# A change to a kernel

A Trainium2 kernel in raw Bass. Each change is traced through the code before it is run; then its result is given, and at the end why.

## The inputs

From the reference program:

~~~python
kernel_name = 'mk_gnn_preln_d1_gnn_r8_5bf8d1'
_drawn_inputs = setup_inputs
def setup_inputs(seed: int=0):
    np.random.seed(seed)
    _w = jnp.asarray
    def _rec_inputs():
        import jax
        import jax.numpy as jnp
        _gk = jax.random.key(seed)
        x = -0.000202 + 1 * jax.random.normal(jax.random.fold_in(_gk, 1), (12500, 128), jnp.float32)
        src = jax.random.randint(jax.random.fold_in(_gk, 2), (400000,), 0, 12500, jnp.int32)
        dst = jnp.minimum((12500 * jax.random.uniform(jax.random.fold_in(_gk, 3), (400000,)) ** 2.0).astype(jnp.int32), 99999)
        _o = jnp.argsort(dst, stable=True)
        src = src[_o]
        dst = dst[_o]
        edge_attr_64 = 0.000155561 + 1.00019 * jax.random.normal(jax.random.fold_in(_gk, 11), (400000, 64), jnp.float32)
        return (x, src, dst, edge_attr_64)
    x, src, dst, edge_attr_64 = _rec_inputs()
    def _L0_gnn_setup():
        import jax, jax.numpy as jnp
        import numpy as np
        N_NODES, N_EDGES = (6250, 75000)
        NODE_DIM, EDGE_DIM = (128, 64)
        H, HD = (4, 32)
        key = jax.random.key(seed)
        k = jax.random.split(key, 6)
        node_features = jax.random.normal(k[0], (N_NODES, NODE_DIM), jnp.float32)
        edge_indices = jax.random.randint(k[1], (2, N_EDGES), 0, N_NODES, jnp.int32)
        edge_features = jax.random.normal(k[2], (N_EDGES, EDGE_DIM), jnp.float32)
        W_node = jax.random.normal(k[3], (H * HD, NODE_DIM), jnp.float32) / np.sqrt(NODE_DIM).astype(np.float32)
        W_edge = jax.random.normal(k[4], (H * HD, EDGE_DIM), jnp.float32) / np.sqrt(EDGE_DIM).astype(np.float32)
        a = jax.random.normal(k[5], (H, 3 * HD), jnp.float32)
        return {'node_features': node_features, 'edge_indices': edge_indices, 'edge_features': edge_features, 'W_node': W_node, 'W_edge': W_edge, 'a': a}
    _L0_gnn_all = _L0_gnn_setup()
    _L0_gnn_in = {k: v for k, v in _L0_gnn_all.items() if k in ('W_node', 'W_edge', 'a')}
    del _L0_gnn_all
    return {'x': x, 'src': src, 'dst': dst, 'edge_attr_64': edge_attr_64, 'L0_gnn_W_node': _L0_gnn_in['W_node'], 'L0_gnn_W_edge': _L0_gnn_in['W_edge'], 'L0_gnn_a': _L0_gnn_in['a']}
def setup_inputs(seed=0):
    import zlib
    import numpy as np
    out = dict(_drawn_inputs(seed))
    spreads = {}
    factors = {}
    for name, (base, spread) in spreads.items():
        noise = np.random.default_rng([zlib.crc32(name.encode()), seed]).standard_normal(out[name].shape)
        drawn = base * np.exp(spread * noise) if base else spread * noise
        out[name] = jnp.asarray(drawn.astype(out[name].dtype))
    for name, factor in factors.items():
        out[name] = (out[name] * factor).astype(out[name].dtype)
    return out
~~~

## The kernel

This version passes the check below. Parts that the changes do not touch are left out, as marked.

~~~python
from contextlib import ExitStack
import concourse.bass as bass
from concourse import mybir
F32 = mybir.dt.float32
BF16 = mybir.dt.bfloat16
I32 = mybir.dt.int32
ALU = mybir.AluOpType
ACT = mybir.ActivationFunctionType
AX_X = mybir.AxisListType.X
P = 128
CHUNK = 25
SLOTS = CHUNK + 1
GROUP = 7
OUT_GROUP = 14
EPS = 1e-5
SLOPE = 0.2
ZERO_PARTS = 10
def gnn_kernel(nc, x, src, dst_runs, dst, heads, run_edges, feats, w_node, w_node_t, w_edge, a_cols, out):
    E, N, D = dst.shape[0] * dst.shape[1], out.shape[0], out.shape[1]
    H = 4
    HD = D // H
    FE = w_edge.shape[1]
    RUN = E // P
    T = RUN // CHUNK
    PAIRS = SLOTS // 2
    KT = N // P
    HW = HD + 1
    W = H * HW
    RW = W + H
    HEADS, HEAD = dst.shape
    QT = HEADS // P
    NG, NO = KT // GROUP, KT // OUT_GROUP
    assert HEADS == QT * P and RUN == T * CHUNK and T % 2 == 1 and N == KT * P and KT % (2 * GROUP) == 0
    table = nc.dram_tensor("table", (N, W), F32).ap()
    tgt_table = nc.dram_tensor("tgt_table", (N, H), F32).ap()
    first_edge = nc.dram_tensor("first_edge", (N, 1), I32).ap()
    seeds = nc.dram_tensor("seeds", (E + N, H), F32).ap()
    running = nc.dram_tensor("running", (E + P, RW), F32).ap()
# ... lines 39 to 41 left out
    seeds_v = seeds[0:E, :].rearrange("(p c) h -> p (c h)", p=P)
# ... lines 43 to 45 left out
    with ExitStack() as ctx:
        def sb(name, shape, dt=F32):
            return ctx.enter_context(nc.sbuf_tensor(name, shape, dt))
        def sem(name):
            return ctx.enter_context(nc.semaphore(name))
        wn = sb("wn", [P, D])
        we2 = sb("we2", [P, 2, FE])
        ac = sb("ac", [P, 3])
        ab = sb("ab", [P, 3, H])
        wc = sb("wc", [P, RW])
        wscore = sb("wscore", [P, 2, H])
        ident = sb("ident", [P, P])
        ones = sb("ones", [P, P])
        node_i = sb("node_i", [P, KT + 1], I32)
        node_id = sb("node_id", [P, KT + 1])
        group_i = sb("group_i", [P, GROUP, P], I32)
        group_id = sb("group_id", [P, GROUP, P])
# ... lines 63 to 70 left out
        half_id = sb("half_id", [P, KT])
# ... lines 72 to 91 left out
        re_i = sb("re_i", [P, 5], I32)
        re = sb("re", [P, 5])
        cont = sb("cont", [P, 1])
        tail_id = sb("tail_id", [P, 1])
        bt = sb("bt", [P, 4])
        rep = sb("rep", [P, 1])
        diag = sb("diag", [P, H, P])
        same = sb("same", [P, P])
        tail_next_i = sb("tail_next_i", [P, 1], I32)
# ... lines 101 to 127 left out
        zeros = terms[:, :, :, :].rearrange("p h w s -> p (h w s)")[:, 0:RUN * H // ZERO_PARTS]
        x_all = [rows[:, :, :, :].rearrange("p b c w -> p (b c w)")[:, 0:KT * D // 2],
                 fade_w[:, :, :, :, :].rearrange("p b h w s -> p (b h w s)")[:, 0:KT * D // 2]]
        def as_groups(buffer, width):
            return buffer[:, 0:2 * OUT_GROUP * width].rearrange("p (b k w) -> p b k w", b=2, k=OUT_GROUP)
# ... lines 133 to 138 left out
        run_spare_i = sb("run_spare_i", [P, 1], I32)
        run_spare = sb("run_spare", [P, 1])
# ... lines 141 to 147 left out
        banks = ctx.enter_context(nc.psum_tensor("banks", [P, 8, 512], F32))
        def pair(name):
            return [sem(f"{name}{b}") for b in range(2)]
        heads_in, weights_in, edges_in = sem("heads_in"), sem("weights_in"), sem("edges_in")
        zeros_set, seeds_zeroed = sem("zeros_set"), sem("seeds_zeroed")
        node_iota, ident_zero, ident_set, ones_set, ids_ready = sem("node_iota"), sem("ident_zero"), sem("ident_set"), sem("ones_set"), sem("ids_ready")
        cleared, spread_a, vectors, weights_ready = sem("cleared"), sem("spread_a"), sem("vectors"), sem("weights_ready")
        assert ZERO_PARTS < NG
        X_PARTS = [(0, 1), (1, KT // GROUP // 2)]
        x_part = [pair(f"x_part{n}_") for n in range(len(X_PARTS))]
        shifted, held = sem("shifted"), sem("held")
        located, pool_past, dve_past = sem("located"), sem("pool_past"), sem("dve_past")
        heads_moved, compared, pieces_summed, piece_ready, probe_in, probed = sem("heads_moved"), sem("compared"), sem("pieces_summed"), sem("piece_ready"), pair("probe_in"), sem("probed")
        x_stats, x_aggr, x_var, x_dev, x_rstd, x_normed = sem("x_stats"), sem("x_aggr"), sem("x_var"), sem("x_dev"), sem("x_rstd"), sem("x_normed")
        transposed, ht_ready, projected, tab_ready, table_out, tgt_kept = pair("transposed"), sem("ht_ready"), sem("projected"), sem("tab_ready"), pair("table_out"), sem("tgt_kept")
        tgt_out, node_step, nodes_placed, first_out = sem("tgt_out"), sem("node_step"), sem("nodes_placed"), sem("first_out")
        edge_step, tail_diag, tail_spread, same_ready, tail_ready, tail_end_in, tail_step = (
            sem("edge_step"), sem("tail_diag"), sem("tail_spread"), sem("same_ready"), sem("tail_ready"), sem("tail_end_in"), sem("tail_step"))
# ... lines 166 to 178 left out
            sem("last_staged"), pair("fin_in"), pair("xg_in"), sem("fin_step"), sem("fin_exp_in"), sem("fin_exp"), sem("fin_free"),
            sem("y_ready"), pair("y_out"))
        block = ctx.enter_context(nc.Block())
        def at_least(eng, s, value):
            if not (isinstance(value, int) and value <= 0):
                eng.wait_ge(s, value)
        def pairwise(eng, n, step, lagging=None, lag=1):
            def both(t, b, before):
                step(t, b, before)
                if lagging and not (isinstance(t, int) and t < lag):
                    if lag == 1:
                        lagging(t - 1, 1 - b, before if b else before - 1)
                    else:
                        lagging(t - 2, b, before - 1)
            peeled = 2 + n % 2
            for t in range(peeled):
                both(t, t % 2, t // 2)
            with eng.Fori(0, (n - peeled) // 2) as j:
                for i in range(2):
                    both(peeled + 2 * j + i, (peeled + i) % 2, (peeled + i) // 2 + j)
            if lagging:
                for t in range(n - lag, n):
                    lagging(t, t % 2, t // 2)
        assert NG % 2 == 0 and NO % 2 == 1
        @block.sync
        def _(sp):
            sp.dma_start(heads_i[:, :], heads).then_inc(heads_in, 16)
            sp.dma_start(wn[:, :], w_node).then_inc(weights_in, 16)
            sp.dma_start(wc[:, 0:W].rearrange("p (h w) -> p h w", h=H)[:, :, 0:HD],
                         w_node_t.rearrange("p (h w) -> p h w", h=H)).then_inc(weights_in, 16)
            for half in range(2):
                sp.dma_start(we2[:, half, :], w_edge).then_inc(weights_in, 16)
            sp.dma_start(ac[:, :], a_cols).then_inc(weights_in, 16)
            sp.dma_start(re_i[:, :], run_edges).then_inc(edges_in, 16)
            x_pairs = x_v.rearrange("p (a b n) -> p b a n", b=2, n=GROUP * D)
            x_to = [x_all[b].rearrange("p (a n) -> p a n", n=GROUP * D) for b in range(2)]
            for n, (i, j) in enumerate(X_PARTS):
                for b in range(2):
                    sp.dma_start(x_to[b][:, i:j, :], x_pairs[:, b, i:j, :]).then_inc(x_part[n][b], 16)
            def load_inputs(t, b):
                sp.dma_start(src_c[:, b, :], src[:, bass.ds(t * CHUNK, CHUNK)]).then_inc(src_in[b], 16)
                sp.dma_start(dst_c[:, b, :], dst_runs[:, bass.ds(t * CHUNK, SLOTS)]).then_inc(dstc_in[b], 16)
                sp.dma_start(feat_c[:, b, :, :].rearrange("p i e -> p (i e)"), feats[bass.ds(t * P, P), :]).then_inc(feat_in[b], 16)
            for b in range(2):
                load_inputs(b, b)
            sp.wait_ge(zeros_set, 1)
            with sp.Fori(0, ZERO_PARTS) as j:
                sp.wait_ge(piece_ready, j + (NG - ZERO_PARTS))
                sp.dma_start(seeds_v[:, bass.ds(j * (RUN * H // ZERO_PARTS), RUN * H // ZERO_PARTS)], zeros).then_inc(seeds_zeroed, 16)
            sp.wait_ge(tgt_kept, NG)
            sp.dma_start(tgt_table_v, tgt_all[:, :, :].rearrange("p k h -> p (k h)")).then_inc(tgt_out, 16)
            sp.wait_ge(located, 1)
            sp.dma_start(fe[0:P - 1, KT:KT + 1], fe[1:P, 0:1]).then_inc(shifted, 16)
            sp.wait_ge(nodes_placed, 1)
            sp.dma_start(first_edge_v, fe_i[:, :]).then_inc(first_out, 16)
            sp.wait_ge(run_seed_in, 16)
            for b in range(2):
                sp.wait_ge(seed_out[b], 16 * GROUP * NG // 2)
            sp.dma_start(seeds_v[:, 0:H], run_seed[:, :]).then_inc(seeds_ready, 16)
            sp.wait_ge(seeds_ready, 16)
            def store_running(t, b, before):
                sp.wait_ge(dump_ready, t + 1)
                sp.dma_start(running_v[:, bass.ds(t * (CHUNK * RW), CHUNK * RW)],
                             dump[:, b, :, :].rearrange("p c w -> p (c w)")).then_inc(dumped[b], 16)
            def load_chunk(t, b, before):
                at_least(sp, terms_ready, t - 1)
                if not isinstance(t, int) or t >= 2:
                    load_inputs(t, b)
                sp.dma_start(seed_c[:, b, :, :], seeds_v[:, bass.ds(t * (CHUNK * H), CHUNK * H)].rearrange("p (c h) -> p c h", h=H)).then_inc(seed_in[b], 16)
            pairwise(sp, T, load_chunk, store_running, lag=2)
            def load_x_again(g, b, before):
                at_least(sp, y_ready, g - 1)
                sp.dma_start(x_g[:, b, :, :], x_v[:, bass.ds(g * (OUT_GROUP * D), OUT_GROUP * D)].rearrange("p (k d) -> p k d", k=OUT_GROUP)).then_inc(xg_in[b], 16)
            def store_y(g, b, before):
                sp.wait_ge(y_ready, g + 1)
                sp.dma_start(out_v[:, bass.ds(g * (OUT_GROUP * D), OUT_GROUP * D)], y_g[:, b, :, :].rearrange("p k d -> p (k d)")).then_inc(y_out[b], 16)
            sp.wait_ge(terms_ready, T)
            pairwise(sp, NO, load_x_again, store_y, lag=2)
            sp.wait_ge(y_out[0], 16 * ((NO + 1) // 2))
            sp.wait_ge(y_out[1], 16 * (NO // 2))
        @block.gpsimd
        def _(pool):
            def gather(to, rows_of, idx):
                return pool.indirect_dma_start(to, None, rows_of, bass.IndirectOffsetOnAxis(ap=idx, axis=0))
            def scatter(rows_of, idx, values):
                return pool.indirect_dma_start(rows_of, bass.IndirectOffsetOnAxis(ap=idx, axis=0), values, None)
            pool.iota(node_i[:, :], pattern=[[1, KT + 1]], base=0, channel_multiplier=KT).then_inc(node_iota, 1)
            pool.iota(group_i[:, :, :], pattern=[[1, GROUP], [KT, P]], base=0, channel_multiplier=0).then_inc(node_iota, 1)
            pool.iota(run_spare_i[:, :], pattern=[[0, 1]], base=E, channel_multiplier=1).then_inc(node_iota, 1)
            pool.memset(ident[:, :], 0.0).then_inc(ident_zero, 1)
            pool.memset(ones[:, :], 1.0).then_inc(ones_set, 1)
            pool.wait_ge(ident_zero, 1)
            pool.affine_select(out=ident[:, :], in_=ident[:, :], compare_op=ALU.not_equal, fill=1.0, base=0,
                               pattern=[[-1, P]], channel_multiplier=1).then_inc(ident_set, 1)
            pool.memset(zeros, 0.0).then_inc(zeros_set, 1)
            def probe(s, b, before):
                at_least(pool, probed, GROUP * (s - 1))
                pool.wait_ge(piece_ready, s + 1)
                pool.sem_inc(pool_past, 1)
                for i in range(GROUP):
                    gather(probe_rows[b][:, i, :], dst, piece_i[:, b, i:i + 1]).then_inc(probe_in[b], 16)
            pairwise(pool, NG, probe)
            def place_seeds():
                pool.wait_ge(edges_in, 16)
                pool.wait_ge(tgt_out, 16)
                gather(run_seed[:, :], tgt_table, re_i[:, 0:1]).then_inc(run_seed_in, 16)
                pool.wait_ge(seeds_zeroed, 16 * ZERO_PARTS)
                def scatter_seeds(g, b, before):
                    pool.wait_ge(staged, 2 * g + 2)
                    pool.sem_inc(pool_past, 1)
                    for i in range(GROUP):
                        scatter(seeds, seed_idx[:, b, i:i + 1], seed_val[:, b, i, :]).then_inc(seed_out[b], 16)
                pairwise(pool, NG, scatter_seeds)
                pool.wait_ge(first_out, 16)
                pool.wait_ge(tail_ready, 1)
                gather(tail_end_i[:, :], first_edge, tail_next_i[:, :]).then_inc(tail_end_in, 16)
            for b in range(2):
                pool.wait_ge(table_out[b], 16 * NG // 2)
            def gather_chunk(t, b, before):
                pool.wait_ge(src_in[b], 16 * (before + 1))
                pool.sem_inc(pool_past, 1)
                for c in range(CHUNK):
                    gather(rows[:, b, c, :], table, src_c[:, b, c:c + 1]).then_inc(rows_in[b], 16)
            def gather_and_seed(t, b, before):
                gather_chunk(t, b, before)
                if isinstance(t, int) and t == 0:
                    place_seeds()
# ... lines 306 to 313 left out
            def gather_last(g, b, before):
                pool.wait_ge(last_staged, g + 1)
                at_least(pool, y_ready, g - 1)
                pool.sem_inc(pool_past, 1)
                for i in range(OUT_GROUP):
                    gather(fin_rows[:, b, i, :], running[0:E, :], last_idx[:, b, i:i + 1]).then_inc(fin_in[b], 16)
            pairwise(pool, NO, gather_last)
        @block.tensor
        def _(pe):
            pe.wait_ge(weights_in, 16 * 5)
            pe.wait_ge(spread_a, H)
            pe.matmul(banks[:, 7, 0:2 * H], wn[:, :], ab[:, 0:2, :].rearrange("p j h -> p (j h)"), start=True, stop=True).then_inc(vectors, 1)
            pe.matmul(banks[:, 7, 2 * H:3 * H], we2[:, :, :].rearrange("p a f -> p (a f)"), ab[:, 2, :], start=True, stop=True).then_inc(vectors, 1)
            pe.wait_ge(tail_diag, 1)
            pe.wait_ge(ones_set, 1)
            pe.matmul(banks[:, 6, 0:P], ones[:, :], diag[:, 0, :], start=True, stop=True).then_inc(tail_spread, 1)
            pe.wait_ge(ident_set, 1)
            pe.wait_ge(weights_ready, 3)
            pe.wait_ge(same_ready, 1)
            def sum_pieces(g, b, before):
                pe.wait_ge(compared, g + 1)
                at_least(pe, piece_ready, g)
                for i in range(GROUP):
                    for q in range(QT):
                        last = pe.matmul(banks[:, 7, i:i + 1], past[:, q, i, :], ones_b[:, :], start=(q == 0), stop=(q == QT - 1))
                last.then_inc(pieces_summed, 1)
            def project(g, b, before):
                pe.wait_ge(x_normed, g + 1)
                at_least(pe, ht_ready, 2 * g)
                for i in range(GROUP):
                    last = pe.transpose(banks[:, 2 * b + i // 4, (i % 4) * P:(i % 4 + 1) * P], xn[:, b, i, :], ident[:, :])
                last.then_inc(transposed[b], 1)
                pe.wait_ge(ht_ready, 2 * g + 2)
                at_least(pe, tab_ready, g)
                for i in range(GROUP):
                    last = pe.matmul(banks[:, 4 + i // 3, (i % 3) * RW:(i % 3 + 1) * RW], ht[:, i * P:(i + 1) * P], wc[:, :],
                                     start=True, stop=True)
                last.then_inc(projected, 1)
            pairwise(pe, NG, sum_pieces, project)
            pe.wait_ge(tab_ready, NG)
            def score_chunk(t, b, before):
                pe.wait_ge(feat_in[b], 16 * (before + 1))
                for i in range(PAIRS):
                    last = pe.matmul(banks[:, b, i * 2 * H:(i + 1) * 2 * H], feat_c[:, b, i, :],
                                     wscore[:, :, :].rearrange("p a h -> p (a h)"), start=True, stop=True)
                last.then_inc(scores_ready, 1)
            pairwise(pe, T, score_chunk)
            pe.wait_ge(gmax_diag, 1)
            pe.matmul(banks[:, 2, :], ones[:, :], diag[:, :, :].rearrange("p h q -> p (h q)"), start=True, stop=True).then_inc(gmax_spread, 1)
            pe.wait_ge(tail_scaled, 1)
            pe.matmul(banks[:, 3, 0:W], same[:, :], tail_s[:, :, :].rearrange("p h w -> p (h w)"), start=True, stop=True).then_inc(tail_sums, 1)
        @block.scalar
        def _(act):
            def count_piece(s, b, before):
                act.wait_ge(probe_in[b], 16 * GROUP * (before + 1))
                for i in range(GROUP):
                    at_least(act, probed, s * GROUP + i - 1)
                    act.activation(signs[:, (b + i) % 2, :], probe_rows[b][:, i, :], ACT.Sign, bias=half_id[:, bass.ds(s * GROUP + i, 1)], scale=-1.0,
                                   accum_out=below[:, bass.ds(s * GROUP + i, 1)]).then_inc(probed, 1)
            def deviation(g, b, before):
                act.wait_ge(x_var, g + 1)
                at_least(act, x_rstd, g - 1)
                act.activation(dev[:, b, :], var[:, :], ACT.Sqrt).then_inc(x_dev, 1)
            def relu(g, b, before):
                act.wait_ge(transposed[b], before + 1)
                at_least(act, projected, g)
                flat = banks[:, 2 * b:2 * b + 2, :].rearrange("p a n -> p (a n)")
                act.activation(ht[:, 0:4 * P], flat[:, 0:4 * P], ACT.Relu).then_inc(ht_ready, 1)
                act.activation(ht[:, 4 * P:GROUP * P], flat[:, 4 * P:GROUP * P], ACT.Relu).then_inc(ht_ready, 1)
            def take_rows(g, b, before):
                act.wait_ge(projected, g + 1)
                at_least(act, table_out[b], 16 * before)
                act.activation(tab[:, b, 0:GROUP - 1, :].rearrange("p (a i) w -> p a (i w)", i=3), banks[:, 4:6, 0:3 * RW], ACT.Copy)
                act.activation(tab[:, b, GROUP - 1, :], banks[:, 6, 0:RW], ACT.Copy).then_inc(tab_ready, 1)
                act.wait_ge(tab_ready, g + 1)
                act.activation(tgt_all[:, bass.ds(g * GROUP, GROUP), :], tab[:, b, :, W:RW], ACT.Copy).then_inc(tgt_kept, 1)
                act.dma_start(table_v[:, bass.ds(g * GROUP, GROUP), :], tab[:, b, :, 0:W]).then_inc(table_out[b], 16)
            def relu_and_count(g, b, before):
                relu(g, b, before)
                count_piece(g, b, before)
                take_rows(g, b, before)
            pairwise(act, NG, deviation, relu_and_count)
            act.wait_ge(nodes_placed, 3)
            act.wait_ge(tgt_kept, NG)
            def stage_seeds(g, b, before):
                at_least(act, seed_out[b], 16 * GROUP * before)
                act.activation(seed_idx[:, b, :], seed_at[:, bass.ds(g * GROUP, GROUP)], ACT.Copy).then_inc(staged, 1)
                act.activation(seed_val[:, b, :, :], tgt_all[:, bass.ds(g * GROUP, GROUP), :], ACT.Copy).then_inc(staged, 1)
            pairwise(act, NG, stage_seeds)
            def exps(t, b):
                act.wait_ge(expo_ready, t + 1)
                act.activation(expd[:, :, :, :], expo[:, :, :, :], ACT.Exp).then_inc(exps_ready, 1)
            def widen(t, b):
                act.wait_ge(fade_ready, t + 1)
                at_least(act, summed, t - 1)
                act.activation(fade_w[:, b, :, :, :], fade[:, b, :, None, :].to_broadcast([P, H, HW, SLOTS]), ACT.Copy).then_inc(fade_wide, 1)
            def carry(t, b):
                act.wait_ge(summed, t)
                act.activation(terms[:, :, :, 0], sums[:, 1 - b, :, :, CHUNK], ACT.Copy).then_inc(carried, 1)
            def empty(t, b, before):
                act.wait_ge(summed, t + 1)
                at_least(act, dumped[b], 16 * before)
                act.activation(dump[:, b, :, 0:W].rearrange("p c (h w) -> p h w c", h=H), sums[:, b, :, :, 1:SLOTS], ACT.Copy)
                act.activation(dump[:, b, :, W:RW].rearrange("p c h -> p h c"), top[:, b, :, 1:SLOTS], ACT.Copy).then_inc(dump_ready, 1)
            def weights(t, b, before):
                exps(t, b)
                widen(t, b)
                if not (isinstance(t, int) and t == 0):
                    carry(t, b)
# ... lines 423 to 425 left out
            def stage_last(g, b, before):
                at_least(act, fin_in[b], 16 * OUT_GROUP * before)
                act.activation(last_idx[:, b, :], last_at[:, bass.ds(g * OUT_GROUP, OUT_GROUP)], ACT.Copy).then_inc(last_staged, 1)
            def fin_exps(g, b, before):
                act.wait_ge(fin_exp_in, g + 1)
                act.activation(d1[:, :, :], fin_top[:, :, :], ACT.Exp, scale=-1.0).then_inc(fin_exp, 1)
            pairwise(act, NO, stage_last, fin_exps)
        @block.vector
        def _(dve):
            dve.wait_ge(heads_in, 16)
            dve.tensor_copy(head[:, 0, :], heads_i[:, :]).then_inc(ids_ready, 1)
            dve.memset(ones_b[:, :], 1.0)
            dve.wait_ge(node_iota, 3)
            dve.tensor_copy(group_id[:, :, :], group_i[:, :, :])
            dve.tensor_copy(run_spare[:, :], run_spare_i[:, :])
            dve.tensor_copy(node_id[:, :], node_i[:, :]).then_inc(ids_ready, 1)
            dve.tensor_scalar(half_id[:, :], node_i[:, 0:KT], -0.5, None, ALU.add)
            dve.memset(ab[:, :, :], 0.0).then_inc(cleared, 1)
            dve.memset(wscore[:, :, :], 0.0).then_inc(cleared, 1)
            dve.wait_ge(ids_ready, 2)
            def compare(s, b, before):
                at_least(dve, heads_moved, s)
                at_least(dve, pieces_summed, s)
                for q in range(QT):
                    last = dve.tensor_scalar(past[:, q, :, :], group_id[:, :, :], head[:, b, q:q + 1], None, ALU.is_gt)
                last.then_inc(compared, 1)
                dve.tensor_scalar(head[:, 1 - b, :], head[:, b, :], -float(GROUP), None, ALU.add).then_inc(heads_moved, 1)
            def find_piece(s, b, before):
                dve.wait_ge(pieces_summed, s + 1)
                at = bass.ds(s * GROUP, GROUP)
                dve.tensor_scalar(piece[:, at], banks[:, 7, 0:GROUP], -1.0, 0.0, ALU.add, ALU.max)
                at_least(dve, probe_in[b], 16 * GROUP * before)
                dve.tensor_scalar(piece_i[:, b, :], banks[:, 7, 0:GROUP], -1.0, 0.0, ALU.add, ALU.max).then_inc(piece_ready, 1)
            dve.wait_ge(cleared, 2)
            dve.wait_ge(weights_in, 16 * 5)
            for h in range(H):
                dve.tensor_copy(ab[HD * h:HD * (h + 1), :, h], ac[HD * h:HD * (h + 1), :]).then_inc(spread_a, 1)
            dve.wait_ge(vectors, 2)
            dve.tensor_copy(wc[:, 0:W].rearrange("p (h w) -> p h w", h=H)[:, :, HD], banks[:, 7, 0:H])
            dve.tensor_copy(wc[:, W:RW], banks[:, 7, H:2 * H]).then_inc(weights_ready, 1)
            for half in range(2):
                dve.tensor_copy(wscore[FE * half:FE * (half + 1), half, :], banks[FE * half:FE * (half + 1), 7, 2 * H:3 * H]).then_inc(weights_ready, 1)
            step = 0
            def link(s, ins):
                nonlocal step
                step += 1
                ins.then_inc(s, 1)
                dve.wait_ge(s, step)
            dve.wait_ge(edges_in, 16)
            link(edge_step, dve.tensor_copy(re[:, :], re_i[:, :]))
            link(edge_step, dve.tensor_tensor(cont[:, :], re[:, 1:2], re[:, 2:3], ALU.is_equal))
            link(edge_step, dve.scalar_tensor_tensor(tail_id[:, :], re[:, 1:2], 1.0, cont[:, :], ALU.add, ALU.mult))
            link(edge_step, dve.tensor_scalar(tail_id[:, :], tail_id[:, :], -1.0, None, ALU.add))
            link(edge_step, dve.tensor_tensor(bt[:, 0:1], re[:, 3:4], re[:, 1:2], ALU.is_equal))
            link(edge_step, dve.tensor_tensor(bt[:, 1:2], re[:, 3:4], re[:, 4:5], ALU.is_equal))
            link(edge_step, dve.tensor_tensor(bt[:, 2:3], bt[:, 0:1], bt[:, 1:2], ALU.mult))
            link(edge_step, dve.tensor_scalar(bt[:, 3:4], bt[:, 2:3], -1.0, 1.0, ALU.mult, ALU.add))
            link(edge_step, dve.tensor_tensor(rep[:, :], bt[:, 3:4], cont[:, :], ALU.mult))
            dve.tensor_scalar(tail_next_i[:, :], re[:, 1:2], 1.0, None, ALU.add).then_inc(tail_ready, 1)
            dve.wait_ge(ident_set, 1)
            dve.tensor_scalar(diag[:, 0, :], ident[:, :], tail_id[:, 0:1], None, ALU.mult).then_inc(tail_diag, 1)
            dve.wait_ge(tail_spread, 1)
            dve.tensor_scalar(same[:, :], banks[:, 6, 0:P], tail_id[:, 0:1], None, ALU.is_equal).then_inc(same_ready, 1)
            def moments(g, b, before):
                for n, (i, j) in enumerate(X_PARTS):
                    if isinstance(g, int) and i == g // 2 or not isinstance(g, int) and i > 0:
                        dve.wait_ge(x_part[n][b], 16)
                at_least(dve, x_normed, g - 1)
                for i in range(GROUP):
                    last = dve.bn_stats(st[:, i, :], x_all[b][:, bass.ds(before * (GROUP * D) + i * D, D)])
                last.then_inc(x_stats, 1)
                dve.wait_ge(x_stats, g + 1)
                dve.sem_inc(dve_past, 1)
                for i in range(GROUP):
                    last = dve.bn_aggr(mv[:, b, i, :], st[:, i, :])
                last.then_inc(x_aggr, 1)
                at_least(dve, x_dev, g)
                dve.wait_ge(x_aggr, g + 1)
                dve.tensor_scalar(var[:, :], mv[:, b, :, 1], EPS, None, ALU.add).then_inc(x_var, 1)
            def normalize(g, b, before):
                dve.wait_ge(x_dev, g + 1)
                at_least(dve, x_normed, g)
                dve.reciprocal(rstd[:, :], dev[:, b, :]).then_inc(x_rstd, 1)
                dve.wait_ge(x_rstd, g + 1)
                at_least(dve, transposed[b], before)
                for i in range(GROUP):
                    last = dve.tensor_scalar(xn[:, b, i, :], x_all[b][:, bass.ds(before * (GROUP * D) + i * D, D)], mv[:, b, i, 0:1], rstd[:, i:i + 1], ALU.subtract, ALU.mult)
                last.then_inc(x_normed, 1)
            def find_and_measure(t, b, before):
                compare(t, b, before)
                moments(t, b, before)
                if not (isinstance(t, int) and t == 0):
                    normalize(t - 1, 1 - b, before if b else before - 1)
                find_piece(t, b, before)
            pairwise(dve, NG, find_and_measure)
            normalize(NG - 1, 1, NG // 2 - 1)
            step = 0
            link(node_step, dve.memset(fe[:, KT:KT + 1], float(E)))
            dve.wait_ge(probed, KT)
            link(node_step, dve.tensor_scalar(below[:, :], below[:, :], 0.5, HEAD / 2, ALU.mult, ALU.add))
            dve.scalar_tensor_tensor(fe[:, 0:KT], piece[:, :], float(HEAD), below[:, :], ALU.mult, ALU.add).then_inc(located, 1)
            dve.wait_ge(shifted, 16)
            link(node_step, dve.tensor_tensor(deg[:, :], fe[:, 1:KT + 1], fe[:, 0:KT], ALU.subtract))
            link(node_step, dve.tensor_scalar(some[:, :], deg[:, :], 0.0, None, ALU.is_gt))
# ... lines 530 to 533 left out
            dve.tensor_copy(fe_i[:, :], fe[:, 0:KT]).then_inc(nodes_placed, 1)
            dve.tensor_tensor(seed_at[:, :], seed_at[:, :], spare[:, :], ALU.add).then_inc(nodes_placed, 1)
            dve.tensor_scalar(last_at[:, :], fe[:, 1:KT + 1], -1.0, 0.0, ALU.add, ALU.max).then_inc(nodes_placed, 1)
            dve.memset(keep[:, :, 0], 0.0)
            for b in range(2):
                dve.memset(fade[:, b, :, 0], 0.0)
                dve.memset(top[:, b, :, :], 0.0)
            dve.memset(tgt_s[:, :, CHUNK], 0.0)
            dve.wait_ge(seeds_zeroed, 16 * ZERO_PARTS)
            dve.memset(terms[:, :, :, 0], 0.0).then_inc(carries, 1)
            dve.wait_ge(carries, 1)
            def scan(dst_ap, factors, plus, combine):
                return dve.tensor_tensor_scan(dst_ap, factors, plus, 0.0, ALU.mult, combine)
            def flat(ap):
                return ap.rearrange("p h s -> p (h s)")
            def flat4(ap):
                return ap.rearrange("p h w s -> p (h w s)")
            def chunk(t, b, before):
                at_least(dve, summed, t)
                dve.wait_ge(dstc_in[b], 16 * (before + 1))
                dve.tensor_tensor(keep[:, :, 1:SLOTS], dst_c[:, b, None, 1:SLOTS].to_broadcast([P, H, CHUNK]),
                                  dst_c[:, b, None, 0:CHUNK].to_broadcast([P, H, CHUNK]), ALU.is_equal).then_inc(kept, 1)
                dve.wait_ge(seed_in[b], 16 * (before + 1))
                dve.tensor_copy(seed_s[:, :, 0], tgt_s[:, :, CHUNK])
                dve.tensor_copy(seed_s[:, :, 1:SLOTS], seed_c[:, b, :, :].rearrange("p c h -> p h c")).then_inc(seeded, 1)
                dve.wait_ge(seeded, t + 1)
                dve.wait_ge(kept, t + 1)
                scan(flat(tgt_s[:, :, :]), flat(keep[:, :, :]), flat(seed_s[:, :, :]), ALU.add).then_inc(tgt_filled, 1)
                dve.wait_ge(tgt_filled, t + 1)
                dve.wait_ge(scores_ready, t + 1)
                dve.tensor_tensor(att[:, :, :], banks[:, b, 0:CHUNK * H].rearrange("p (c h) -> p h c", h=H), tgt_s[:, :, 1:SLOTS], ALU.add).then_inc(added, 1)
                dve.wait_ge(added, t + 1)
                dve.wait_ge(rows_in[b], 16 * CHUNK * (before + 1))
                rows_h = rows[:, b, :, :].rearrange("p c (h w) -> p h w c", h=H)
                dve.tensor_tensor(att[:, :, :], att[:, :, :], rows_h[:, :, HD, :], ALU.add).then_inc(scored, 1)
                dve.wait_ge(scored, t + 1)
                dve.scalar_tensor_tensor(att[:, :, :], att[:, :, :], SLOPE, att[:, :, :], ALU.mult, ALU.max).then_inc(leaked, 1)
                dve.wait_ge(leaked, t + 1)
                dve.tensor_copy(att_s[:, :, 0], top[:, 1 - b, :, CHUNK])
                dve.tensor_scalar(att_s[:, :, 1:SLOTS], att[:, :, :], 0.0, None, ALU.max).then_inc(floored, 1)
                dve.wait_ge(floored, t + 1)
                at_least(dve, dump_ready, t - 1)
                scan(flat(top[:, b, :, :]), flat(keep[:, :, :]), flat(att_s[:, :, :]), ALU.max).then_inc(topped, 1)
                dve.wait_ge(topped, t + 1)
                dve.tensor_tensor(expo[:, 0, :, :], keep[:, :, 1:SLOTS], top[:, b, :, 0:CHUNK], ALU.mult).then_inc(faded, 1)
                dve.tensor_tensor(expo[:, 1, :, :], att[:, :, :], top[:, b, :, 1:SLOTS], ALU.subtract)
                dve.wait_ge(faded, t + 1)
                dve.tensor_tensor(expo[:, 0, :, :], expo[:, 0, :, :], top[:, b, :, 1:SLOTS], ALU.subtract).then_inc(expo_ready, 1)
                dve.memset(rows_h[:, :, HD, :], 1.0)
                dve.wait_ge(exps_ready, t + 1)
                dve.scalar_tensor_tensor(expd[:, 0, :, :], expo[:, 0, :, :], 0.0, expd[:, 0, :, :], ALU.is_ge, ALU.max).then_inc(held, 1)
                dve.wait_ge(held, t + 1)
                dve.scalar_tensor_tensor(fade[:, b, :, 1:SLOTS], expd[:, 0, :, :], 1.0, keep[:, :, 1:SLOTS], ALU.min, ALU.mult).then_inc(fade_ready, 1)
                at_least(dve, summed, t)
                dve.wait_ge(fade_ready, t + 1)
                dve.tensor_tensor(terms[:, :, :, 1:SLOTS], rows_h, expd[:, 1, :, None, :].to_broadcast([P, H, HW, CHUNK]), ALU.mult).then_inc(terms_ready, 1)
                dve.wait_ge(terms_ready, t + 1)
                dve.wait_ge(fade_wide, t + 1)
# ... lines 592 to 638 left out
def kernel(**inputs):
# ... lines 640 to 678 left out
    args = {n: nc.dram_tensor(f"in_{n}", v.shape, mybir.dt.from_np(v.dtype), kind="ExternalInput").ap() for n, v in arrays.items()}
    out = nc.dram_tensor("out", (padded, d), F32, kind="ExternalOutput").ap()
# ... lines 681 to 684 left out
~~~

## The check

Each version is built for the chip and then run in the instruction-level simulator with its race detector on. The run must end, and the outputs must be finite and agree with the reference within bounds. A version can fail by a data race, a semaphore race, a deadlock, NaN or inf, wrong values, a read of memory that it has not written, or a refusal by the build. The simulator fills memory that was never written with NaN and refuses most reads of bytes that still belong to an earlier tile.

## Change 1, to the kernel above

~~~diff
--- before.py
+++ after.py
@@ -152,10 +152,9 @@
         zeros_set, seeds_zeroed = sem("zeros_set"), sem("seeds_zeroed")
         node_iota, ident_zero, ident_set, ones_set, ids_ready = sem("node_iota"), sem("ident_zero"), sem("ident_set"), sem("ones_set"), sem("ids_ready")
         cleared, spread_a, vectors, weights_ready = sem("cleared"), sem("spread_a"), sem("vectors"), sem("weights_ready")
-        assert ZERO_PARTS < NG
-        X_PARTS = [(0, 1), (1, KT // GROUP // 2)]
-        x_part = [pair(f"x_part{n}_") for n in range(len(X_PARTS))]
-        shifted, held = sem("shifted"), sem("held")
+        assert ZERO_PARTS == 2 * (NG // 2 - 2)
+        x_first, x_next = pair("x_first"), pair("x_next")
+        shifted, held, halved = sem("shifted"), sem("held"), sem("halved")
         located, pool_past, dve_past = sem("located"), sem("pool_past"), sem("dve_past")
         heads_moved, compared, pieces_summed, piece_ready, probe_in, probed = sem("heads_moved"), sem("compared"), sem("pieces_summed"), sem("piece_ready"), pair("probe_in"), sem("probed")
         x_stats, x_aggr, x_var, x_dev, x_rstd, x_normed = sem("x_stats"), sem("x_aggr"), sem("x_var"), sem("x_dev"), sem("x_rstd"), sem("x_normed")
@@ -212,19 +211,25 @@
             sp.dma_start(re_i[:, :], run_edges).then_inc(edges_in, 16)
             x_pairs = x_v.rearrange("p (a b n) -> p b a n", b=2, n=GROUP * D)
             x_to = [x_all[b].rearrange("p (a n) -> p a n", n=GROUP * D) for b in range(2)]
-            for n, (i, j) in enumerate(X_PARTS):
+            def load_x(a, arrived):
                 for b in range(2):
-                    sp.dma_start(x_to[b][:, i:j, :], x_pairs[:, b, i:j, :]).then_inc(x_part[n][b], 16)
+                    sp.dma_start(x_to[b][:, bass.ds(a, 1), :], x_pairs[:, b, bass.ds(a, 1), :]).then_inc(arrived[b], 16)
+            load_x(0, x_first)
+            load_x(1, x_next)
+            sp.wait_ge(zeros_set, 1)
+            with sp.Fori(0, NG // 2 - 2) as j:
+                for b in range(2):
+                    sp.wait_ge(x_next[b], 16 * (j + 1))
+                sp.wait_ge(x_stats, 2 * j + 2)
+                load_x(j + 2, x_next)
+                for half in range(2):
+                    sp.dma_start(seeds_v[:, bass.ds((2 * j + half) * (RUN * H // ZERO_PARTS), RUN * H // ZERO_PARTS)], zeros).then_inc(seeds_zeroed, 16)
             def load_inputs(t, b):
                 sp.dma_start(src_c[:, b, :], src[:, bass.ds(t * CHUNK, CHUNK)]).then_inc(src_in[b], 16)
                 sp.dma_start(dst_c[:, b, :], dst_runs[:, bass.ds(t * CHUNK, SLOTS)]).then_inc(dstc_in[b], 16)
                 sp.dma_start(feat_c[:, b, :, :].rearrange("p i e -> p (i e)"), feats[bass.ds(t * P, P), :]).then_inc(feat_in[b], 16)
             for b in range(2):
                 load_inputs(b, b)
-            sp.wait_ge(zeros_set, 1)
-            with sp.Fori(0, ZERO_PARTS) as j:
-                sp.wait_ge(piece_ready, j + (NG - ZERO_PARTS))
-                sp.dma_start(seeds_v[:, bass.ds(j * (RUN * H // ZERO_PARTS), RUN * H // ZERO_PARTS)], zeros).then_inc(seeds_zeroed, 16)
             sp.wait_ge(tgt_kept, NG)
             sp.dma_start(tgt_table_v, tgt_all[:, :, :].rearrange("p k h -> p (k h)")).then_inc(tgt_out, 16)
             sp.wait_ge(located, 1)
@@ -320,16 +325,6 @@
             pairwise(pool, NO, gather_last)
         @block.tensor
         def _(pe):
-            pe.wait_ge(weights_in, 16 * 5)
-            pe.wait_ge(spread_a, H)
-            pe.matmul(banks[:, 7, 0:2 * H], wn[:, :], ab[:, 0:2, :].rearrange("p j h -> p (j h)"), start=True, stop=True).then_inc(vectors, 1)
-            pe.matmul(banks[:, 7, 2 * H:3 * H], we2[:, :, :].rearrange("p a f -> p (a f)"), ab[:, 2, :], start=True, stop=True).then_inc(vectors, 1)
-            pe.wait_ge(tail_diag, 1)
-            pe.wait_ge(ones_set, 1)
-            pe.matmul(banks[:, 6, 0:P], ones[:, :], diag[:, 0, :], start=True, stop=True).then_inc(tail_spread, 1)
-            pe.wait_ge(ident_set, 1)
-            pe.wait_ge(weights_ready, 3)
-            pe.wait_ge(same_ready, 1)
             def sum_pieces(g, b, before):
                 pe.wait_ge(compared, g + 1)
                 at_least(pe, piece_ready, g)
@@ -349,7 +344,21 @@
                     last = pe.matmul(banks[:, 4 + i // 3, (i % 3) * RW:(i % 3 + 1) * RW], ht[:, i * P:(i + 1) * P], wc[:, :],
                                      start=True, stop=True)
                 last.then_inc(projected, 1)
-            pairwise(pe, NG, sum_pieces, project)
+            def sum_and_prepare(g, b, before):
+                sum_pieces(g, b, before)
+                if isinstance(g, int) and g == 0:
+                    pe.wait_ge(weights_in, 16 * 5)
+                    pe.wait_ge(spread_a, H)
+                    pe.matmul(banks[:, 5, 0:2 * H], wn[:, :], ab[:, 0:2, :].rearrange("p j h -> p (j h)"), start=True, stop=True).then_inc(vectors, 1)
+                    pe.matmul(banks[:, 5, 2 * H:3 * H], we2[:, :, :].rearrange("p a f -> p (a f)"), ab[:, 2, :], start=True, stop=True).then_inc(vectors, 1)
+                if isinstance(g, int) and g == 1:
+                    pe.wait_ge(tail_diag, 1)
+                    pe.wait_ge(ones_set, 1)
+                    pe.matmul(banks[:, 6, 0:P], ones[:, :], diag[:, 0, :], start=True, stop=True).then_inc(tail_spread, 1)
+                    pe.wait_ge(ident_set, 1)
+                    pe.wait_ge(weights_ready, 3)
+                    pe.wait_ge(same_ready, 1)
+            pairwise(pe, NG, sum_and_prepare, project)
             pe.wait_ge(tab_ready, NG)
             def score_chunk(t, b, before):
                 pe.wait_ge(feat_in[b], 16 * (before + 1))
@@ -390,8 +399,16 @@
                 act.dma_start(table_v[:, bass.ds(g * GROUP, GROUP), :], tab[:, b, :, 0:W]).then_inc(table_out[b], 16)
             def relu_and_count(g, b, before):
                 relu(g, b, before)
-                count_piece(g, b, before)
-                take_rows(g, b, before)
+                if isinstance(g, int) and g == 0:
+                    act.wait_ge(halved, 1)
+                    take_rows(g, b, before)
+                elif isinstance(g, int) and g == NG - 1:
+                    take_rows(g, b, before)
+                    count_piece(g - 1, 1 - b, before)
+                    count_piece(g, b, before)
+                else:
+                    count_piece(g - 1, 1 - b, before if b else before - 1)
+                    take_rows(g, b, before)
             pairwise(act, NG, deviation, relu_and_count)
             act.wait_ge(nodes_placed, 3)
             act.wait_ge(tgt_kept, NG)
@@ -436,12 +453,7 @@
             dve.tensor_copy(head[:, 0, :], heads_i[:, :]).then_inc(ids_ready, 1)
             dve.memset(ones_b[:, :], 1.0)
             dve.wait_ge(node_iota, 3)
-            dve.tensor_copy(group_id[:, :, :], group_i[:, :, :])
-            dve.tensor_copy(run_spare[:, :], run_spare_i[:, :])
-            dve.tensor_copy(node_id[:, :], node_i[:, :]).then_inc(ids_ready, 1)
-            dve.tensor_scalar(half_id[:, :], node_i[:, 0:KT], -0.5, None, ALU.add)
-            dve.memset(ab[:, :, :], 0.0).then_inc(cleared, 1)
-            dve.memset(wscore[:, :, :], 0.0).then_inc(cleared, 1)
+            dve.tensor_copy(group_id[:, :, :], group_i[:, :, :]).then_inc(ids_ready, 1)
             dve.wait_ge(ids_ready, 2)
             def compare(s, b, before):
                 at_least(dve, heads_moved, s)
@@ -456,40 +468,53 @@
                 dve.tensor_scalar(piece[:, at], banks[:, 7, 0:GROUP], -1.0, 0.0, ALU.add, ALU.max)
                 at_least(dve, probe_in[b], 16 * GROUP * before)
                 dve.tensor_scalar(piece_i[:, b, :], banks[:, 7, 0:GROUP], -1.0, 0.0, ALU.add, ALU.max).then_inc(piece_ready, 1)
-            dve.wait_ge(cleared, 2)
-            dve.wait_ge(weights_in, 16 * 5)
-            for h in range(H):
-                dve.tensor_copy(ab[HD * h:HD * (h + 1), :, h], ac[HD * h:HD * (h + 1), :]).then_inc(spread_a, 1)
-            dve.wait_ge(vectors, 2)
-            dve.tensor_copy(wc[:, 0:W].rearrange("p (h w) -> p h w", h=H)[:, :, HD], banks[:, 7, 0:H])
-            dve.tensor_copy(wc[:, W:RW], banks[:, 7, H:2 * H]).then_inc(weights_ready, 1)
-            for half in range(2):
-                dve.tensor_copy(wscore[FE * half:FE * (half + 1), half, :], banks[FE * half:FE * (half + 1), 7, 2 * H:3 * H]).then_inc(weights_ready, 1)
             step = 0
+            def start_links():
+                nonlocal step
+                step = 0
             def link(s, ins):
                 nonlocal step
                 step += 1
                 ins.then_inc(s, 1)
                 dve.wait_ge(s, step)
-            dve.wait_ge(edges_in, 16)
-            link(edge_step, dve.tensor_copy(re[:, :], re_i[:, :]))
-            link(edge_step, dve.tensor_tensor(cont[:, :], re[:, 1:2], re[:, 2:3], ALU.is_equal))
-            link(edge_step, dve.scalar_tensor_tensor(tail_id[:, :], re[:, 1:2], 1.0, cont[:, :], ALU.add, ALU.mult))
-            link(edge_step, dve.tensor_scalar(tail_id[:, :], tail_id[:, :], -1.0, None, ALU.add))
-            link(edge_step, dve.tensor_tensor(bt[:, 0:1], re[:, 3:4], re[:, 1:2], ALU.is_equal))
-            link(edge_step, dve.tensor_tensor(bt[:, 1:2], re[:, 3:4], re[:, 4:5], ALU.is_equal))
-            link(edge_step, dve.tensor_tensor(bt[:, 2:3], bt[:, 0:1], bt[:, 1:2], ALU.mult))
-            link(edge_step, dve.tensor_scalar(bt[:, 3:4], bt[:, 2:3], -1.0, 1.0, ALU.mult, ALU.add))
-            link(edge_step, dve.tensor_tensor(rep[:, :], bt[:, 3:4], cont[:, :], ALU.mult))
-            dve.tensor_scalar(tail_next_i[:, :], re[:, 1:2], 1.0, None, ALU.add).then_inc(tail_ready, 1)
-            dve.wait_ge(ident_set, 1)
-            dve.tensor_scalar(diag[:, 0, :], ident[:, :], tail_id[:, 0:1], None, ALU.mult).then_inc(tail_diag, 1)
-            dve.wait_ge(tail_spread, 1)
-            dve.tensor_scalar(same[:, :], banks[:, 6, 0:P], tail_id[:, 0:1], None, ALU.is_equal).then_inc(same_ready, 1)
+            def spread_weights():
+                dve.memset(ab[:, :, :], 0.0).then_inc(cleared, 1)
+                dve.memset(wscore[:, :, :], 0.0).then_inc(cleared, 1)
+                dve.wait_ge(cleared, 2)
+                dve.wait_ge(weights_in, 16 * 5)
+                for h in range(H):
+                    dve.tensor_copy(ab[HD * h:HD * (h + 1), :, h], ac[HD * h:HD * (h + 1), :]).then_inc(spread_a, 1)
+            def place_weights():
+                dve.wait_ge(vectors, 2)
+                dve.tensor_copy(wc[:, 0:W].rearrange("p (h w) -> p h w", h=H)[:, :, HD], banks[:, 7, 0:H])
+                dve.tensor_copy(wc[:, W:RW], banks[:, 7, H:2 * H]).then_inc(weights_ready, 1)
+                for half in range(2):
+                    dve.tensor_copy(wscore[FE * half:FE * (half + 1), half, :], banks[FE * half:FE * (half + 1), 7, 2 * H:3 * H]).then_inc(weights_ready, 1)
+            def find_boundaries():
+                dve.tensor_copy(run_spare[:, :], run_spare_i[:, :])
+                dve.tensor_copy(node_id[:, :], node_i[:, :])
+                dve.tensor_scalar(half_id[:, :], node_i[:, 0:KT], -0.5, None, ALU.add).then_inc(halved, 1)
+                start_links()
+                dve.wait_ge(edges_in, 16)
+                link(edge_step, dve.tensor_copy(re[:, :], re_i[:, :]))
+                link(edge_step, dve.tensor_tensor(cont[:, :], re[:, 1:2], re[:, 2:3], ALU.is_equal))
+                link(edge_step, dve.scalar_tensor_tensor(tail_id[:, :], re[:, 1:2], 1.0, cont[:, :], ALU.add, ALU.mult))
+                link(edge_step, dve.tensor_scalar(tail_id[:, :], tail_id[:, :], -1.0, None, ALU.add))
+                link(edge_step, dve.tensor_tensor(bt[:, 0:1], re[:, 3:4], re[:, 1:2], ALU.is_equal))
+                link(edge_step, dve.tensor_tensor(bt[:, 1:2], re[:, 3:4], re[:, 4:5], ALU.is_equal))
+                link(edge_step, dve.tensor_tensor(bt[:, 2:3], bt[:, 0:1], bt[:, 1:2], ALU.mult))
+                link(edge_step, dve.tensor_scalar(bt[:, 3:4], bt[:, 2:3], -1.0, 1.0, ALU.mult, ALU.add))
+                link(edge_step, dve.tensor_tensor(rep[:, :], bt[:, 3:4], cont[:, :], ALU.mult))
+                dve.tensor_scalar(tail_next_i[:, :], re[:, 1:2], 1.0, None, ALU.add).then_inc(tail_ready, 1)
+                dve.wait_ge(ident_set, 1)
+                dve.tensor_scalar(diag[:, 0, :], ident[:, :], tail_id[:, 0:1], None, ALU.mult).then_inc(tail_diag, 1)
+                dve.wait_ge(tail_spread, 1)
+                dve.tensor_scalar(same[:, :], banks[:, 6, 0:P], tail_id[:, 0:1], None, ALU.is_equal).then_inc(same_ready, 1)
             def moments(g, b, before):
-                for n, (i, j) in enumerate(X_PARTS):
-                    if isinstance(g, int) and i == g // 2 or not isinstance(g, int) and i > 0:
-                        dve.wait_ge(x_part[n][b], 16)
+                if isinstance(g, int):
+                    dve.wait_ge(x_first[b], 16)
+                else:
+                    dve.wait_ge(x_next[b], 16 * before)
                 at_least(dve, x_normed, g - 1)
                 for i in range(GROUP):
                     last = dve.bn_stats(st[:, i, :], x_all[b][:, bass.ds(before * (GROUP * D) + i * D, D)])
@@ -513,10 +538,19 @@
                 last.then_inc(x_normed, 1)
             def find_and_measure(t, b, before):
                 compare(t, b, before)
+                if isinstance(t, int) and t == 0:
+                    spread_weights()
+                    find_piece(t, b, before)
+                    return
+                if isinstance(t, int) and t == 1:
+                    place_weights()
+                    find_piece(t, b, before)
+                    find_boundaries()
+                    moments(0, 0, 0)
                 moments(t, b, before)
-                if not (isinstance(t, int) and t == 0):
-                    normalize(t - 1, 1 - b, before if b else before - 1)
-                find_piece(t, b, before)
+                normalize(t - 1, 1 - b, before if b else before - 1)
+                if not isinstance(t, int):
+                    find_piece(t, b, before)
             pairwise(dve, NG, find_and_measure)
             normalize(NG - 1, 1, NG // 2 - 1)
             step = 0
~~~

### Trace

1. Hunks, in order.
- Semaphores: `X_PARTS`, `x_part` go; `x_first`, `x_next` pairs and `halved` arrive; the assert becomes `ZERO_PARTS == 2 * (NG // 2 - 2)`.
- Sync queue: x is loaded one group pair at a time, interleaved with zero stores to `seeds`; `load_inputs` moves after them.
- PE: the preparatory matmuls move inside `sum_and_prepare` at g = 0 and g = 1; the two `vectors` matmuls go from bank 7 to bank 5; `tail_spread` stays in bank 6.
- ACT: `count_piece` lags one group further; `halved` is awaited at g = 0.
- DVE start: `node_id`, `run_spare`, `half_id` and the memsets of `ab`, `wscore` leave the head of the stream; `ids_ready` now follows `group_id`.
- DVE setup becomes `spread_weights`, `place_weights`, `find_boundaries`; `moments` waits on `x_first` or `x_next`; `find_and_measure` places these at t = 0 and t = 1.

2. Sizes. `ZERO_PARTS = 10`, so the assert needs NG // 2 = 7, that is NG = 14, as NG is asserted even. Then KT = 98 and N = 12544, the first such padding of 12500 nodes. H = 4, HD = 32, GROUP = 7, NO = 7. The assert holds.

3. x loading. `load_x(0, x_first)` and `load_x(1, x_next)`, then j = 0..4 loads pairs 2..6. Can two DMAs on one `x_next[b]` mix counts? Before load j + 2 the queue waits `x_next[b] >= 16 * (j + 1)`, so only one is in flight per semaphore. DVE in the loop waits `16 * before`: t = 2 has before = 1, 16, pair 1; t = 8 has before = 4, 64; t = 13 has before = 6, 96, and six loads give 96. Counts agree.

4. Can the x loop stall? At j = 0 it waits `x_stats >= 2`, raised by moments(0) and moments(1), which need only `x_first`. At j = 4 it waits 10, given by moments 0..9, which need pairs up to 4, issued at j = 2. No cycle. Zero stores number 5 × 2 = 10, offsets 0..9, and DVE waits `16 * ZERO_PARTS`, so that count closes too. `zeros` is set under `zeros_set` before the first store.

5. ACT. At g = 0: relu, wait `halved`, take_rows. At g = 1: `count_piece(0, 0, 0)`. At g = 2 with before = 1, b = 0: `count_piece(1, 1, 0)`, waiting 112. At g = 13: `count_piece(12, 0, 6)` and then `count_piece(13, 1, 6)`, waiting 784 each on `probe_in`, seven probes per parity. Every piece is counted once and in order. `half_id` is written before `halved`, which ACT meets before its first count.

6. Deadlock at the start? DVE t = 0: compare(0), spread_weights, find_piece(0). PE: sum_pieces(0), then `weights_in`, `spread_a`, the vectors matmuls. DVE t = 1: compare(1), `vectors >= 2`, find_piece(1), find_boundaries, whose `tail_spread` comes from PE after sum_pieces(1). PE g = 1 ends on `same_ready`, reached by DVE before moments. ACT deviation(0) needs `x_var` 1, from moments(0); moments(1) waits `x_dev` 1. Nothing waits on a later step of its own queue.

7. The moved matmuls. PE writes
`pe.matmul(banks[:, 5, 0:2 * H], wn[:, :], ...)` and `pe.matmul(banks[:, 5, 2 * H:3 * H], ...)`.
DVE `place_weights` reads `banks[:, 7, 0:H]`, `banks[:, 7, H:2 * H]` and `banks[FE * half:..., 7, 2 * H:3 * H]`. Does anything put the vectors in bank 7? The only printed writer of bank 7 is now `sum_pieces`: `pe.matmul(banks[:, 7, i:i + 1], ...)` for i = 0..6. So the producer writes bank 5 and the consumer reads bank 7. No reader of bank 5 wants the vectors; `project` later overwrites that bank.

8. What does bank 7 hold at that read? Columns 0..6 hold piece counts from sum_pieces(0). Column 7, inside `H:2 * H` = 4:8, and columns 8..11 have no printed writer. So the first copy puts counts into `wc`, the second reads one unwritten column, and the `wscore` copies read unwritten columns only. In the simulator those are NaN, which would go on through `project` and `score_chunk`.

9. Is the read also ordered against PE? PE in g = 1 runs `pe.wait_ge(compared, g + 1)`, that is 2, and `at_least(pe, piece_ready, g)`, that is 1. DVE issues compare(1), which raises `compared` to 2, then updates `head`, then `dve.wait_ge(vectors, 2)`, then the copies out of bank 7. `piece_ready` reached 1 in find_piece(0), which precedes compare(1) on DVE. So PE sum_pieces(1) is released by compare(1), before place_weights, and it writes bank 7 columns 0..6 while DVE reads columns 0:4 and 4:8.

10. Could `vectors` order them? Those matmuls precede sum_pieces(1) on PE, so `vectors >= 2` says nothing of sum_pieces(1). In the other direction PE would need a wait on `weights_ready` before sum_pieces(1), but `pe.wait_ge(weights_ready, 3)` stands after it, in the g = 1 branch. No edge either way. The columns overlap as well as the bank and quadrants. The Trainium skill's PSUM page states that a TensorE write and a VectorE read on the same bank and quadrant at one time raise a collision.

11. Timing of the two faults. Once compare(1) completes, DVE has one small `head` op before its first copy, while PE starts GROUP × QT matmuls in bank 7. The first copy, of columns 0:4, reads only written bytes, so it cannot trip on an unwritten word; it is the race partner. The read of column 7 comes one DVE instruction later. If `vectors` came late, PE would still follow it straight into sum_pieces(1), with `compared` already 2.

12. Remaining places. `same` reads bank 6 after `tail_spread`, and project's first bank 6 write comes after PE's wait on `same_ready`. Vectors in bank 5 meet no other engine so early, as take_rows waits `projected`. `start_links` resets `step` once before the `edge_step` chain, and `node_step` starts from its own `step = 0`. These close.

13. Weighing. The bank mismatch leaves two consequences: an unordered read of bank 7 against sum_pieces(1), and NaN or unwritten words reaching the weights. The race lacks an ordering edge on every schedule and lies at the first of the copies, one instruction ahead of the unwritten column. The forecast is a data race on PSUM bank 7, with NaN or an unwritten read as the runners-up.

Verdict before the run: it fails with a data race (chance of passing: 2 in 100).

### Result

The version read memory that it had not written, or went out of bounds.

~~~text
RuntimeError: Attempt to read data for psum tensor banks (id: 1) accessed memory that's partially uninitialized
~~~

## Trying a fix

Steps 7 and 8 found it: `banks` in the message is the PSUM tensor, and `place_weights` reads its bank 7 beyond columns 0..6, while the `vectors` matmuls write bank 5. All three reads must name bank 5. Separately, the later `count_piece` makes its first looped wait -1.

~~~diff
--- before.py
+++ after.py
@@ -377,5 +377,5 @@
                 act.wait_ge(probe_in[b], 16 * GROUP * (before + 1))
                 for i in range(GROUP):
-                    at_least(act, probed, s * GROUP + i - 1)
+                    at_least(act, probed, s * GROUP + max(i - 1, 0))
                     act.activation(signs[:, (b + i) % 2, :], probe_rows[b][:, i, :], ACT.Sign, bias=half_id[:, bass.ds(s * GROUP + i, 1)], scale=-1.0,
                                    accum_out=below[:, bass.ds(s * GROUP + i, 1)]).then_inc(probed, 1)
@@ -487,8 +487,8 @@
             def place_weights():
                 dve.wait_ge(vectors, 2)
-                dve.tensor_copy(wc[:, 0:W].rearrange("p (h w) -> p h w", h=H)[:, :, HD], banks[:, 7, 0:H])
-                dve.tensor_copy(wc[:, W:RW], banks[:, 7, H:2 * H]).then_inc(weights_ready, 1)
+                dve.tensor_copy(wc[:, 0:W].rearrange("p (h w) -> p h w", h=H)[:, :, HD], banks[:, 5, 0:H])
+                dve.tensor_copy(wc[:, W:RW], banks[:, 5, H:2 * H]).then_inc(weights_ready, 1)
                 for half in range(2):
-                    dve.tensor_copy(wscore[FE * half:FE * (half + 1), half, :], banks[FE * half:FE * (half + 1), 7, 2 * H:3 * H]).then_inc(weights_ready, 1)
+                    dve.tensor_copy(wscore[FE * half:FE * (half + 1), half, :], banks[FE * half:FE * (half + 1), 5, 2 * H:3 * H]).then_inc(weights_ready, 1)
             def find_boundaries():
                 dve.tensor_copy(run_spare[:, :], run_spare_i[:, :])
~~~

`vectors >= 2` orders the bank 5 writes before the three reads, and `weights_ready >= 3` orders those reads before `project` overwrites the bank. `sum_pieces(1)` stays in bank 7, so its race goes too. The changed wait is at least as strong as before, asks only for earlier counts and never goes negative. A fault in the new x loads or in left-out lines could still show, but the printed counts close. Chance of passing: 86 in 100.

The patched version passed the check.

The pass confirms that the bank 5 reads cure the refused read, with the move to bank 5 kept. It does not show that a wait on -1 fails; that hunk was not run alone and is not proven. It also adds more order than needed: at i = 0 it waits for s * GROUP instead of s * GROUP - 1, giving up the one-count slack over the two halves of `signs`. The patched version was not run on a chip.

## Why change 1 failed

The deciding rule is the check's: a DVE copy's read of memory that nothing has written fails. Before the change the `vectors` matmuls wrote the very columns of bank 7 that DVE copied, and PE reached `sum_pieces` only after its waits on `weights_ready` and `same_ready`.

A chip would be harmed too: by the code, piece counts and stale words would enter `wc` and `wscore`. It was not run there.

The trace in hindsight. Steps 7 and 8 reached the cause. The end of step 8 did not come about: the simulator refused the read, so no NaN went on through `project` and `score_chunk`. Step 13 ranked wrongly: "The race lacks an ordering edge on every schedule and lies at the first of the copies". A missing edge was taken to mean that the detector reports at that copy, which nothing printed supports. Column 7 is unwritten on every schedule and is read one instruction later. The race with `sum_pieces(1)` stands by the code but was not reported; the patched version's reads of bank 5 remove it as well.

Step 5 is incomplete. With `peeled` = 2, ACT's g = 1 is symbolic, so `at_least(act, probed, s * GROUP + i - 1)` does not skip, and at s = 0, i = 0 the wait is on -1. The patched version waits for 0 there. What a wait on -1 does was not shown, since the refused read ended the only run that had one.

To carry over. When a matmul's output moves to another PSUM bank, check every reader's bank and column range against the writers; a read of a column that nothing has written by then fails on every schedule. Here that read was reported, and the race at the neighbouring read was not.
